# A change to a kernel

A Trainium2 kernel in raw Bass. Each change is traced through the code before it is run; then its result is given, and at the end why.

## The inputs

The reference program's inputs, by name, type and shape:

~~~text
x: float32 [4, 1024, 256]
ctx_1024: float32 [4, 77, 256]
mask_Bx1xS2_bf1: bool [4, 1, 77]
L0_attn_gamma: float32 [256]
L0_attn_w_qkv: float32 [3072, 256]
L0_attn_w_out: float32 [256, 1024]
L0_xattn_Wk: float32 [256, 256]
L0_xattn_bk: float32 [256]
L0_xattn_Wv: float32 [256, 256]
L0_xattn_bv: float32 [256]
L0_xattn_Wq: float32 [256, 256]
L0_xattn_bq: float32 [256]
L0_xattn_Wo: float32 [256, 256]
L0_xattn_bo: float32 [256]
L0_ffn_norm1_w: float32 [256]
L0_ffn_norm2_w: float32 [256]
L0_ffn_Wq: float32 [256, 256]
L0_ffn_Wdkv: float32 [128, 256]
L0_ffn_Wuk: float32 [256, 128]
L0_ffn_Wuv: float32 [256, 128]
L0_ffn_Wo: float32 [256, 256]
L0_ffn_ln_g: float32 [128]
L0_ffn_ln_b: float32 [128]
L0_ffn_gate_w: float32 [4, 256]
L0_ffn_gate_b: float32 [4]
L0_ffn_W1: float32 [4, 1024, 256]
L0_ffn_b1: float32 [4, 1024]
L0_ffn_W2: float32 [4, 256, 1024]
L0_ffn_b2: float32 [4, 256]
~~~

## The kernel

This version passes the check below. Parts that the changes do not touch are left out, as marked.

~~~python
from contextlib import ExitStack
import numpy as np
import concourse.bass as bass
from concourse import mybir
F32 = mybir.dt.float32
BF16 = mybir.dt.bfloat16
I32 = mybir.dt.int32
U32 = mybir.dt.uint32
U8 = mybir.dt.uint8
U16 = mybir.dt.uint16
ALU = mybir.AluOpType
ACT = mybir.ActivationFunctionType
AX = mybir.AxisListType
P = 128
BATCH, T, D = 4, 1024, 256
NT = T // P
KT = D // P
BANK = 512
HEADS, HD = 8, 128
XHEADS, XHD, CTX = 16, 16, 77
# ... lines 21 to 24 left out
EXPERTS, HID = 4, 1024
ROW_TILES = BATCH * NT
MOE_TILES = ROW_TILES + EXPERTS - 1
HK = HID // P
MASKED = -3.0e38
LIST = BATCH * T + P
# ... lines 31 to 33 left out
TURN_SELF, TURN_CROSS, TURN_CROSS_OUT, TURN_LATENT, TURN_NEXT, TURN_LATENT_OUT, TURN_GATE = range(7)
TURNS = 6
PROJ_SELF, PROJ_CROSS, PROJ_LATENT = range(3)
PROJS = 3
NORM_SELF, NORM_CROSS, NORM_LATENT, NORM_KV, NORM_NEXT, NORM_GATE = range(6)
NORMS = 5
HALF = NT // 2
# ... lines 41 to 53 left out
WIDE = 12
CHUNK_BANKS = (0, 1, 2, 6)
# ... lines 56 to 85 left out
def plan_banks():
    taken = {chunk_count(s, TURN_LEAD): chunk_count(s, TAKE_LEAD) + 1 for s in range(CHUNKS)}
    taken |= {turn_count(u, TURN_LEAD): turn_count(u, TAKE_LEAD) + 1 for u in range(len(UNITS))}
    banks, needs, last = [], [], {}
    for m in range(MAX_SLOTS):
        bank = m % 7 if m < WIDE else CHUNK_BANKS[m % 4]
        banks.append(bank)
        needs.append(taken[last[bank]] if bank in last else None)
        last[bank] = m
# ... lines 95 to 108 left out
class Count:
    def __init__(self, base=0):
        self.base, self.n = base, 0
    def __call__(self, more=1):
        self.n += more
        return self.base + self.n
DVE_STEPS, POOL_STEPS, ROUTE_STEPS = 52, 28, 16
def decoder_block(nc, d):
    with ExitStack() as ctx:
        def sb(name, shape, dt=F32):
            return ctx.enter_context(nc.sbuf_tensor(name, shape, dt))
# ... lines 120 to 127 stand in the diff
        ones_f = sb("ones_f", [1, P])
        gamma = sb("gamma", [P, KT])
        norm1 = sb("norm1", [P, KT])
# ... lines 131 to 136 left out
        gate_b = sb("gate_b", [P, EXPERTS])
# ... lines 138 to 146 left out
        xw_v = sb("xw_v", [P, KT, D])
        xw_o = sb("xw_o", [P, KT, D])
        mw_qd = sb("mw_qd", [P, KT, D + LAT])
# ... lines 150 to 156 stand in the diff
            (head_rows, "head_rows"), (rope_q, "rope_q"), (rope_k, "rope_k"), (tile_at, "tile_at"), (list_at, "list_at"),
            (pad_id, "pad_id"),
            (w_out, "w_out"), (xw_q, "xw_q"), (xw_k, "xw_k"), (xw_v, "xw_v"), (xw_o, "xw_o"),
            (mw_qd, "mw_qd"), (mw_kv, "mw_kv"), (mw_o, "mw_o"), (w_gate, "w_gate"),
        ]
        SCATTERS = 16 * NT
        FIRST_CONSTS, CONSTS = 16 * len(first_consts), 16 * (len(consts) + 1)
# ... lines 164 to 168 left out
        rows = sb("rows", [P, NT, D])
# ... lines 170 to 173 left out
        scale = sb("scale", [P, NT])
        scale2 = sb("scale2", [P, NT])
# ... lines 176 to 181 stand in the diff
        c_eps6 = sb("c_eps6", [P, NT])
        c_nhalf = sb("c_nhalf", [P, NT])
# ... lines 184 to 186 left out
        logits = sb("logits", [P, NT, EXPERTS])
        list_end = sb("list_end", [P, EXPERTS])
# ... lines 189 to 197 left out
        neg_max = sb("neg_max", [P, 2, NT])
# ... lines 199 to 261 left out
        late_t = r(KT, T)
        best = r(NT)
        onehot = r(NT, EXPERTS)
        onehot_b = r(NT, EXPERTS, dt=BF16)
        cum = [r(NT, EXPERTS) for _ in range(2)]
        dest_f = r(NT)
        dest = r(NT, dt=U32)
# ... lines 269 to 293 left out
        ps = ctx.enter_context(nc.psum_tensor("ps", [P, 8, BANK], F32))
# ... lines 295 to 306 left out
        turn_done = sem("turn_done")
        turn_taken = sem("turn_taken")
        qk_done = sem("qk_done")
        qk_taken = sem("qk_taken")
        v_done = sem("v_done")
# ... lines 312 to 317 stand in the diff
        pt_done = sem("pt_done")
        pt_taken = sem("pt_taken")
# ... lines 320 to 322 left out
        proj_added = sem("proj_added")
# ... lines 324 to 361 left out
        gate_done = sem("gate_done")
        zeros_out = sem("zeros_out")
        moe_w_in = sem("moe_w_in")
        counts_ready = sem("counts_ready")
        counts_done = sem("counts_done")
        route_step = sem("route_step")
        route_ready = sem("route_ready")
# ... lines 369 to 388 left out
        def _(sp):
# ... lines 390 to 403 left out
            sp.dma_start(d["out"][BATCH * T:BATCH * T + 2 * P, :].rearrange("(a p) n -> p a n", p=P),
                         xp[:, 0:1, :].to_broadcast([P, 2, D])).then_inc(zeros_out, 16)
            def batch_io(b, next_row):
# ... lines 407 to 412 left out
                sp.wait_ge(proj_added, b * (PROJS * NT) + NT)
                load_rows(next_row)
                sp.wait_ge(turn_done, b * (4 * TURNS) + 4 * TURN_NEXT + 4)
# ... lines 416 to 420 left out
            sp.wait_ge(mout_taken, BATCH * 4 * NG)
            sp.wait_ge(turn_taken, (BATCH - 1) * (4 * TURNS) + 4 * TURN_NEXT + 4)
# ... lines 423 to 432 left out
            sp.wait_ge(rows_scattered, SCATTERS * BATCH)
# ... lines 434 to 442 left out
            sp.wait_ge(lists_done, BATCH + 1)
# ... lines 444 to 457 left out
        def _(pool):
# ... lines 459 to 462 left out
            nc.gpsimd.memset(ones_b[:], 1.0).then_inc(consts_made, 1)
# ... lines 464 to 470 left out
            def part(tile, half):
# ... lines 472 to 475 left out
            def self_scales(step, b, use, halves=range(2)):
                for h in halves:
# ... lines 478 to 484 left out
                    nc.gpsimd.tensor_scalar(u, v, float(D) ** 0.5, 1e-12, ALU.mult, ALU.max).then_inc(pool_step, 1)
# ... lines 486 to 488 left out
                    nc.gpsimd.tensor_tensor(part(scale, h), u, part(c_root, h), ALU.mult).then_inc(scales_ready, 1)
            def layer_scales(step, b, use):
                for h in range(2):
                    pool.wait_ge(stats_ready, norm_count(b, use, h))
                    combine(step, part(tmp1, h), part(mv[:, :, 1], h), part(c_eps5, h), ALU.add)
                    nc.gpsimd.tensor_tensor(part(scale, h), part(tmp1, h), part(c_nhalf, h), ALU.pow).then_inc(scales_ready, 1)
            first = Count()
            self_scales(first, 0, NORM_SELF)
            for b in range(0, BATCH):
# ... lines 498 to 500 left out
                pool.wait_ge(rows_ready, b * (TURNS * NT) + (TURN_CROSS + 1) * NT)
                nc.gpsimd.tensor_tensor(xres, xres, bo[:].unsqueeze(1).to_broadcast([P, NT, D]), ALU.add).then_inc(bo_added, 1)
                for h in range(2):
                    var, u, v = part(mv[:, :, 1], h), part(tmp1, h), part(tmp2, h)
                    pool.wait_ge(stats_ready, norm_count(b, NORM_LATENT, h))
                    nc.gpsimd.tensor_scalar(v, var, 1.0 + 1e-6, 1e-6 * 1e-5, ALU.mult, ALU.add).then_inc(pool_step, 1)
                    pool.wait_ge(pool_step, step())
                    nc.gpsimd.tensor_tensor(part(scale2, h), v, part(c_nhalf, h), ALU.pow).then_inc(scales_ready, 1)
                    combine(step, u, var, part(c_eps5, h), ALU.add)
                    nc.gpsimd.tensor_tensor(part(scale, h), u, part(c_nhalf, h), ALU.pow).then_inc(xp_scaled, 1)
                pool.wait_ge(rows_ready, b * (TURNS * NT) + (TURN_LATENT + 1) * NT)
# ... lines 512 to 529 left out
                for h in range(2):
# ... lines 531 to 535 left out
                    nc.gpsimd.tensor_tensor(part(scale, h), u, part(c_nhalf, h), ALU.pow).then_inc(scales_ready, 1)
                assert step.n == POOL_STEPS, ("POOL_STEPS", step.n)
                pool.wait_ge(route_ready, b + 1)
                nc.gpsimd.tensor_tensor(pool_pause[:], c_half[:], c_half[:], ALU.add)
                place = [bass.IndirectOffsetOnAxis(ap=dest[:, t:t + 1], axis=0) for t in range(NT)]
                if b < BATCH - 1:
                    for t in range(NT):
                        pool.wait_ge(max_done, (b + 1) * (HEADS * NT) + SCATTER_AT[t])
                        nc.gpsimd.indirect_dma_start(d["sorted_rows"], place[t], rows[:, t, :], None).then_inc(rows_scattered, 16)
                        nc.gpsimd.indirect_dma_start(d["sorted_res"], place[t], xres_ids[:, t, :], None).then_inc(res_scattered, 16)
                else:
                    for t in range(NT):
                        nc.gpsimd.indirect_dma_start(d["sorted_rows"], place[t], rows[:, t, :], None).then_inc(rows_scattered, 16)
# ... lines 549 to 570 left out
        def _(act):
            act.wait_ge(first_in, FIRST_CONSTS)
            def turn_copy(b, use, dst, vec):
                for n in range(2):
                    for kt in range(KT):
                        i = KT * n + kt
                        act.wait_ge(turn_done, b * (4 * TURNS) + 4 * use + i + 1)
                        nc.scalar.activation(dst[:, kt, n * BANK:(n + 1) * BANK], ps[:, 4 + i, :], ACT.Copy,
                                             scale=vec[:, kt:kt + 1] if vec is not None else 1.0).then_inc(turn_taken, 1)
            turn_copy(0, TURN_SELF, turned_t, gamma)
            for b in range(0, BATCH):
                def take_qkv(h, par, qk=range(4), v=range(2)):
                    for i in qk:
# ... lines 584 to 590 stand in the diff
                                             ps[:, 4 + (4 + i) % 3, :], ACT.Copy).then_inc(v_taken, 1)
                def take_probs(h, part):
                    for u in range((12 * part) // 8, (12 * (part + 1)) // 8):
                        g, kb = (0, u) if u < 4 else (1, u - 4)
                        lo = max(kb - 4 * g, 0) * P
                        act.wait_ge(pt_done, b * (HEADS * 12) + h * 12 + u + 1)
                        if u >= 4:
                            act.wait_ge(pv_done, b * (HEADS * 12) + h * 12 + u - 3)
# ... lines 599 to 604 stand in the diff
                            take_probs(before, t)
                        n = (t + 1) * P
                        buf = 2 * (t % 2)
# ... lines 608 to 614 stand in the diff
                for i in range(0, HEADS // 2 - 1):
                    for u in range(2):
                        self_exps(i * 2 + u + 1, (u + 1) % 2, i * 2 + u)
                        take_qkv(i * 2 + u + 2, u % 2)
                self_exps(HEADS - 1, (HEADS - 1) % 2, HEADS - 2)
                for part in range(8):
                    take_probs(HEADS - 1, part)
                act.wait_ge(consts_in, CONSTS)
                turn_copy(b, TURN_CROSS, turned_t, None)
# ... lines 624 to 631 left out
                for n in range(2):
                    act.wait_ge(lat_turned, b * 2 + n + 1)
                    nc.scalar.activation(lat_t[:, n * BANK:(n + 1) * BANK], ps[:, 6 + n, :], ACT.Identity,
                                         scale=lat_gb[:, 0:1], bias=lat_gb[:, 1:2]).then_inc(lat_taken, 1)
# ... lines 636 to 663 left out
                for n in range(ITEMS + 2):
                    if n < ITEMS:
                        item_exps(n)
                    if n >= 2 and n - 1 in FIRST_ITEM:
# ... lines 668 to 674 stand in the diff
            def take_h(j, par):
                act.wait_ge(eh_done, j * 2 + 1)
                for k in range(4):
                    nc.scalar.activation(h_t[par][:, k, :], ps[:, 1 + 2 * par, k * P:(k + 1) * P], ACT.Relu,
                                         bias=b1_now[par][:, k:k + 1]).then_inc(eh_act, 1)
# ... lines 680 to 686 left out
        def _(pe):
            pe.wait_ge(first_in, FIRST_CONSTS)
            pe.wait_ge(consts_made, MADE)
            def keep_warm(count, bank, width=2):
                for _ in range(count):
                    nc.tensor.matmul(ps[:, bank, 0:width * D], ident[:], w_out[:, 0:width, :].rearrange("p a n -> p (a n)"),
# ... lines 693 to 699 stand in the diff
                for t in range(4 * n, 4 * n + 4):
                    pe.wait_ge(rows_ready, b * (TURNS * NT) + use * NT + t + 1)
                    for kt in range(KT):
                        last = nc.tensor.transpose(ps[:, 4 + KT * n + kt, (t % 4) * P:(t % 4 + 1) * P],
                                                   src[:, t, kt * P:(kt + 1) * P], ident[:])
                        if t % 4 == 3:
                            last.then_inc(turn_done, 1)
# ... lines 707 to 712 stand in the diff
                def turn(use):
                    turn_rows(b, use, rows)
                def turned(use, n):
                    pe.wait_ge(turn_taken, b * (4 * TURNS) + 4 * use + KT * (n + 1))
                def project(use, lhs, rhs, bias=None, turn_use=None):
                    for t in range(NT):
                        if turn_use is not None and t % HALF == 0:
                            turned(turn_use, t // HALF)
                        if t >= 4:
                            pe.wait_ge(proj_added, b * (PROJS * NT) + use * NT + t - 3)
# ... lines 723 to 729 left out
                def project_q(h, par, which=range(4)):
                    for i in which:
                        if i == 3:
                            pe.wait_ge(qk_taken, b * (4 * HEADS) + h * 4 + 1)
# ... lines 734 to 739 left out
                def project_v(h, par, which=range(2)):
                    for i in which:
                        pe.wait_ge(qk_taken, b * (4 * HEADS) + h * 4 + i + 2)
                        for t in range(4):
                            for kt in range(KT):
                                last = nc.tensor.matmul(ps[:, 4 + (4 + i) % 3, t * P:(t + 1) * P],
                                                        turned_t[:, kt, (4 * i + t) * P:(4 * i + t + 1) * P],
                                                        w_head[par][:, kt, 2 * HD:3 * HD],
                                                        start=(kt == 0), stop=(kt == KT - 1))
                        last.then_inc(v_done, 1)
                def scores(h, par, t):
                    n = (t + 1) * P
                    buf = 2 * (t % 2)
                    if t == 0:
                        pe.wait_ge(qk_taken, b * (4 * HEADS) + h * 4 + 4)
                    if not isinstance(h, int) or h * NT + t >= 2:
# ... lines 756 to 767 stand in the diff
                    g, kb = BLOCKS[u]
                    t0 = max(kb, 4 * g)
# ... lines 770 to 772 left out
                    for t in range(t0, 4 * g + 4):
                        last = nc.tensor.transpose(ps[:, 4 + u % 2, (t - 4 * g) * P:(t - 4 * g + 1) * P],
                                                   probs[par][:, TRI[t] + kb * P:TRI[t] + (kb + 1) * P], ident[:])
                    last.then_inc(pt_done, 1)
                def use_probs(h, par, u):
# ... lines 778 to 782 left out
                    nc.tensor.matmul(ps[:, 6 + g, lo:BANK], v_rows[par][:, kb, :], probs_t[u % 4][:, lo:BANK],
                                     start=(kb == 0), stop=True, skip_group_check=True).then_inc(pv_done, 1)
                def products(h, par, part):
                    for u in range((12 * part) // 8, (12 * (part + 1)) // 8):
# ... lines 787 to 789 left out
                    if part == 7:
                        use_probs(h, par, 11)
                def wait_weights(h_pairs, slot):
                    pe.wait_ge(w_in[slot], b * (16 * HEADS // 2) + 16 * h_pairs + 16)
# ... lines 794 to 809 stand in the diff
                        par = (u + 1) % 2
                        for t in range(NT):
# ... lines 812 to 898 left out
                def back(turn_use, src, taken, count):
                    pe.wait_ge(taken, count)
                    for t in range(NT):
                        if t >= 4:
                            pe.wait_ge(rows_ready, b * (TURNS * NT) + turn_use * NT + t - 3)
# ... lines 904 to 1059 left out
                        item_products(n, kb)
                turn_rows(b, TURN_NEXT, self_rows)
                back(TURN_LATENT_OUT, mout_t, mout_taken, b * (NG * 4) + NG * 4)
# ... lines 1063 to 1082 stand in the diff
                return pe.value_load(tile_ei[0:1, bass.ds(j, 1)], min_val=0, max_val=EXPERTS - 1)
            def turn_x(slot, landed):
                pe.wait_ge(ex_in[slot], landed)
                for kt in range(KT):
                    last = nc.tensor.transpose(ps[:, 0, kt * P:(kt + 1) * P], xs_in[slot][:, kt * P:(kt + 1) * P], ident[:])
# ... lines 1088 to 1128 left out
        def _(dve):
# ... lines 1130 to 1137 left out
            def row_stats(step, src, half):
                for t in range(HALF * half, HALF * (half + 1)):
                    last = nc.vector.bn_stats(stats[:, t, :], src[:, t, :])
                finish_stats(step, last, half)
            def normed_rows(b, use, half, src, dst, by, done):
                dve.wait_ge(scales_ready, norm_count(b, use, half))
                for t in range(HALF * half, HALF * (half + 1)):
                    nc.vector.tensor_scalar(dst[:, t, :], src[:, t, :], mv[:, t, 0:1], by[:, t:t + 1],
                                            ALU.subtract, ALU.mult).then_inc(done, 1)
            def self_norm(step, b, use):
                for h in range(2):
# ... lines 1149 to 1154 stand in the diff
            dve.wait_ge(consts_in, CONSTS)
            nc.vector.tensor_copy(list_end[:], list_at[:]).then_inc(dve_step, 1)
            dve.wait_ge(dve_step, first())
            for b in range(0, BATCH):
                step = Count(b * DVE_STEPS + first.n)
                def add_projection(use, src, dst, norm_rows):
                    count = b * (PROJS * NT) + use * NT
                    for t in range(NT):
                        dve.wait_ge(proj_done, count + t + 1)
                        nc.vector.tensor_tensor(dst[:, t, :], src[:, t, :], ps[:, t % 4, 0:D], ALU.add).then_inc(proj_added, 1)
                        if t % HALF >= 1:
                            dve.wait_ge(proj_added, count + t)
                            nc.vector.bn_stats(stats[:, t - 1, :], dst[:, t - 1, :])
                        if t % HALF == HALF - 1:
                            dve.wait_ge(proj_added, count + t + 1)
                            finish_stats(step, nc.vector.bn_stats(stats[:, t, :], dst[:, t, :]), t // HALF)
                        if t == HALF + 1:
                            norm_rows(0)
                    norm_rows(1)
                def tile_max(h, par, t):
# ... lines 1175 to 1183 stand in the diff
                def tile_norm(h, par, t):
                    n = (t + 1) * P
                    dve.wait_ge(inv_done, b * (HEADS * NT) + h * NT + t + 1)
                    nc.vector.tensor_scalar(probs[par][:, TRI[t]:TRI[t] + n], probs[par][:, TRI[t]:TRI[t] + n],
                                            inv_sum[:, par, t:t + 1], None, ALU.mult).then_inc(probs_done, 1)
                def take_out(h, g):
                    dve.wait_ge(pv_done, b * (HEADS * 12) + h * 12 + (4 if g == 0 else 12))
                    dve.wait_ge(consts_made, MADE)
                    nc.vector.tensor_copy(attn_t[:, h, g * BANK:(g + 1) * BANK] if isinstance(h, int) else
                                          attn_t[:, bass.ds(h, 1), g * BANK:(g + 1) * BANK].rearrange("p o n -> p (o n)"),
                                          ps[:, 6 + g, :]).then_inc(out_taken, 1)
                def head(h, par, before):
                    for t in range(NT):
                        tile_max(h, par, t)
# ... lines 1198 to 1209 stand in the diff
                        head(i * 2 + u + 1, (u + 1) % 2, i * 2 + u)
                masked = Count(b * 9)
# ... lines 1212 to 1215 left out
                nc.vector.tensor_scalar(drop, keep, -1.0, 1.0, ALU.mult, ALU.add)
                nc.vector.tensor_reduce(keep_part[:], keep, AX.X, ALU.add).then_inc(mask_step, 1)
                nc.vector.tensor_scalar(bv_kept, bv[:], keep_col[:], None, ALU.mult)
                nc.vector.tensor_copy(xv[:, :, XHD:XHD + 1], keep_col[:].unsqueeze(1).to_broadcast([CTX, XHEADS, 1])).then_inc(mask_step, 1)
# ... lines 1220 to 1223 left out
                for m in range(KT):
                    dve.wait_ge(xkv_done, b * 3 + m + 1)
                    nc.vector.scalar_tensor_tensor(xk_kept[:, m, :], ps[:, m, 0:CTX], bk[:, m:m + 1], keep,
                                                   ALU.add, ALU.mult).then_inc(xkv_taken, 1)
                dve.wait_ge(xkv_done, b * 3 + 3)
                nc.vector.scalar_tensor_tensor(xv[:, :, 0:XHD], ps[0:CTX, 2, 0:D].rearrange("p (h e) -> p h e", h=XHEADS), keep_col[:],
                                               bv_kept.rearrange("p (h e) -> p h e", h=XHEADS), ALU.mult, ALU.add).then_inc(xkv_taken, 1)
                take_out(HEADS - 1, 0)
                dve.wait_ge(xkv_taken, b * 3 + 2)
                nc.vector.tensor_reduce(xk_mean[:], xk_kept, AX.X, ALU.add).then_inc(mask_step, 1)
                take_out(HEADS - 1, 1)
                dve.wait_ge(mask_step, masked())
                nc.vector.tensor_scalar(xk_mean[:], xk_mean[:], keep_part[:], None, ALU.mult).then_inc(mask_step, 1)
                dve.wait_ge(mask_step, masked())
                for m in range(KT):
                    nc.vector.scalar_tensor_tensor(xk_kept[:, m, :], drop, xk_mean[:, m:m + 1], xk_kept[:, m, :],
                                                   ALU.mult, ALU.add).then_inc(mask_step, 1)
                dve.wait_ge(mask_step, masked(2))
                for i in range(2):
                    nc.vector.tensor_scalar(xk_blocks[:, :, i, :], xk_kept, head_rows[:, i:i + 1], None,
                                            ALU.mult).then_inc(xk_made, 1)
                dve.wait_ge(lists_done, b + 1)
                nc.vector.tensor_scalar(xres_ids[:, :, D:D + 2], xres_ids[:, :, D:D + 2], float(T), None, ALU.add).then_inc(dve_step, 1)
# ... lines 1247 to 1249 left out
                for i in range(4):
                    n, m = divmod(i, KT)
                    dve.wait_ge(xq_done, b * 4 + i + 1)
                    nc.vector.tensor_scalar(xq_t[:, m, n * BANK:(n + 1) * BANK], ps[:, i, :], bq[:, m:m + 1],
                                            float(XHD) ** -0.5, ALU.add, ALU.mult).then_inc(xq_taken, 1)
                def cross_out(c, j):
                    dve.wait_ge(xpv_done, b * (2 * NG) + NG * c + j + 1)
                    nc.vector.tensor_copy(xout_t[:, j, c * BANK:(c + 1) * BANK], ps[:, 6 + j % 2, :]).then_inc(xpv_taken, 1)
                for t in range(NT):
# ... lines 1259 to 1261 left out
                    nc.vector.tensor_reduce(neg, s4, AX.X, ALU.max, negate=True).then_inc(xneg_done, 1)
# ... lines 1263 to 1265 left out
                    nc.vector.tensor_tensor(xs[t % 2].rearrange("p (s h) c -> p s h c", s=NG), s4,
                                            neg.unsqueeze(3).to_broadcast([P, NG, GROUP, CTX]), ALU.add).then_inc(xs_taken, 1)
# ... lines 1268 to 1272 left out
                def back_rows(use, inv):
                    def heads(t):
                        return ps[:, t % 4, :].rearrange("p (h e) -> p h e", e=SLOT)
                    for t in range(NT + 1):
# ... lines 1277 to 1279 left out
                        if t >= 1:
                            dve.wait_ge(dve_step, step())
                            nc.vector.tensor_tensor(rows[:, t - 1, :].rearrange("p (h e) -> p h e", e=XHD), heads(t - 1)[:, :, 0:XHD],
                                                    inv[:, t - 1, :].unsqueeze(2).to_broadcast([P, XHEADS, XHD]),
                                                    ALU.mult).then_inc(rows_ready, 1)
# ... lines 1285 to 1290 left out
                nc.vector.tensor_copy(xp_norm[:, 1, :], scale[:]).then_inc(dve_step, 1)
                dve.wait_ge(dve_step, step())
                def rope(dst, bank, table, i):
# ... lines 1294 to 1298 left out
                    nc.vector.tensor_tensor(y, x, cos, ALU.mult).then_inc(dve_step, 1)
                    for a in range(2):
                        sin = table[:, 2 * i:2 * i + 2, MHD + a * half:MHD + (a + 1) * half].unsqueeze(2).to_broadcast(
                            [P, 2, MHEADS, half])
                        nc.vector.tensor_tensor(u[:, :, :, a * half:(a + 1) * half], x[:, :, :, (1 - a) * half:(2 - a) * half], sin,
                                                ALU.mult).then_inc(dve_step, 1)
                def roped(dst, i, turned, taken):
                    dve.wait_ge(dve_step, turned)
# ... lines 1307 to 1315 left out
                for slots, banks, table, done, taken, free in (
                        (q_slots, (2, 3, 4, 5), rope_q, mq_done, mq_taken, None),
                        (k_slots, K_BANK, rope_k, mk_done, mk_taken, mq_taken)):
                    for i in range(NT // 2):
# ... lines 1320 to 1325 left out
                        turned = step(3)
# ... lines 1327 to 1329 left out
                def max_chunk(s):
# ... lines 1331 to 1334 left out
                    for t, c in pieces:
                        n = cols_of(t, c)
                        part = max_part[:, t - HALF, j:j + 1] if t >= HALF else None
# ... lines 1338 to 1340 left out
                        if c < t // 4:
                            last = nc.vector.tensor_reduce(part, scores, AX.X, ALU.max)
                        else:
# ... lines 1344 to 1350 stand in the diff
                def take_max(u):
                    g, q = UNITS[u]
# ... lines 1353 to 1357 left out
                for s in range(CHUNKS):
# ... lines 1359 to 1365 left out
                    if s in XP_AFTER:
                        t = XP_AFTER.index(s)
                        dve.wait_ge(zeros_out, 16)
                        nc.vector.tensor_scalar(xp[:, t, :], xres[:, t, :], xp_norm[:, 0, t:t + 1], xp_norm[:, 1, t:t + 1],
                                                ALU.subtract, ALU.mult)
                take_max(len(UNITS) - 1)
                for h in range(2):
                    normed_rows(b, NORM_NEXT, h, xin, self_rows, scale, rows_ready)
                back_rows(1, minv)
                def gate_rows(h):
                    dve.wait_ge(scales_ready, norm_count(b, NORM_GATE, h))
                    for t in range(HALF * h, HALF * (h + 1)):
                        nc.vector.scalar_tensor_tensor(rows[:, t, :], xp[:, t, :], scale[:, t:t + 1], norm2[:], ALU.mult,
                                                       ALU.mult).then_inc(rows_ready, 1)
# ... lines 1380 to 1435 stand in the diff
                nc.vector.tensor_scalar(pad_row[:, D + i:D + i + 1], pad_id[:], float(BATCH * T + i * P), None, ALU.add).then_inc(table_step, 1)
            nc.vector.tensor_tensor(e_count, list_end[:], list_at[:], ALU.subtract).then_inc(table_step, 1)
            nc.vector.tensor_copy(pad_rowi, list_end[:]).then_inc(table_step, 1)
            dve.wait_ge(table_step, table(5))
            nc.vector.tensor_tensor(e_more, tile_at[:, 0:ROW_TILES].unsqueeze(1).to_broadcast([P, EXPERTS, ROW_TILES]),
                                    e_count.unsqueeze(2).to_broadcast([P, EXPERTS, ROW_TILES]), ALU.is_lt).then_inc(table_step, 1)
            dve.wait_ge(table_step, table())
            nc.vector.tensor_reduce(e_tiles, e_more, AX.X, ALU.add).then_inc(table_step, 1)
            nc.vector.memset(e_start, 0.0).then_inc(table_step, 1)
            dve.wait_ge(table_step, table(2))
            nc.vector.tensor_scalar(e_tiles, e_tiles, float(P), None, ALU.mult).then_inc(table_step, 1)
# ... lines 1447 to 1457 left out
            nc.vector.tensor_tensor(tile_place, tile_at[:].unsqueeze(1).to_broadcast(all_e), e_start.unsqueeze(2).to_broadcast(all_e),
                                    ALU.subtract).then_inc(table_step, 1)
            nc.vector.tensor_scalar(tile_list, tile_e, float(LIST), None, ALU.mult).then_inc(table_step, 1)
            dve.wait_ge(table_step, table(3))
            nc.vector.tensor_tensor(tile_of, tile_list.unsqueeze(1).to_broadcast(all_e), list_at[:].unsqueeze(2).to_broadcast(all_e),
                                    ALU.is_equal).then_inc(table_step, 1)
            nc.vector.tensor_tensor(tile_place, tile_place, e_count.unsqueeze(2).to_broadcast(all_e), ALU.min).then_inc(table_step, 1)
            dve.wait_ge(table_step, table(2))
            nc.vector.tensor_tensor(tile_place, tile_place, list_at[:].unsqueeze(2).to_broadcast(all_e), ALU.add).then_inc(table_step, 1)
            dve.wait_ge(table_step, table())
            nc.vector.tensor_tensor(tile_place, tile_place, tile_of, ALU.mult).then_inc(table_step, 1)
            dve.wait_ge(table_step, table())
            nc.vector.tensor_reduce(tile_row, tile_place.rearrange("p e j -> p j e"), AX.X, ALU.add).then_inc(table_step, 1)
# ... lines 1471 to 1517 left out
def arrange(x, ctx_1024, mask_Bx1xS2_bf1, L0_attn_gamma, L0_attn_w_qkv, L0_attn_w_out, L0_xattn_Wk, L0_xattn_bk,
# ... lines 1519 to 1521 left out
    def bf16_bits(a):
        return (np.ascontiguousarray(a, np.float32).view(np.uint32) >> 16).astype(np.uint16)
# ... lines 1524 to 1526 left out
    a = {
# ... lines 1528 to 1535 left out
        "bv": np.tile(L0_xattn_bv[places], (CTX, 1)),
        "bo": np.tile(L0_xattn_bo, (P, 1)),
        "norm2": np.tile(L0_ffn_norm2_w, (P, 1)),
        "gate_b": np.tile(L0_ffn_gate_b, (P, 1)),
# ... lines 1540 to 1548 left out
        "mw_kv": np.concatenate([L0_ffn_Wuk, L0_ffn_Wuv]).T,
        "mw_o": by_partition(L0_ffn_Wo.T),
        "w_gate": by_partition(L0_ffn_gate_w.T),
# ... lines 1552 to 1555 left out
    freq = (1.0 / np.float32(10000.0) ** (np.arange(half, dtype=np.float32) / np.float32(half))).astype(np.float32)
    ang = np.arange(T, dtype=np.float32)[:, None] * freq[None, :]
    sin, cos = np.sin(ang), np.cos(ang)
    table = np.concatenate([cos, cos, -sin, sin], 1).astype(np.float32).reshape(NT, P, 2 * MHD).transpose(1, 0, 2)
# ... lines 1560 to 1568 stand in the diff
        "rope_k": table,
        "tile_at": np.tile(np.arange(MOE_TILES, dtype=np.float32) * P, (P, 1)),
        "list_at": np.tile(np.arange(EXPERTS, dtype=np.float32) * LIST, (P, 1)),
        "pad_id": np.arange(P, dtype=np.float32)[:, None],
        "row_ids": np.repeat(np.arange(T, dtype=np.float32).reshape(NT, P).T[:, :, None] - T, 2, 2),
    }
    return {k: np.ascontiguousarray(v) for k, v in a.items()}
def kernel(**inputs):
    import concourse.bacc as bacc
    from concourse.bass_utils import run_bass_kernel_spmd
    arrays = arrange(**{k: np.asarray(v) for k, v in inputs.items()})
# ... lines 1580 to 1588 left out
~~~

## The check

Each version is built for the chip and then run in the instruction-level simulator with its race detector on. The run must end, and the outputs must be finite and agree with the reference within bounds. A version can fail by a data race, a semaphore race, a deadlock, NaN or inf, wrong values, a read of memory that it has not written, or a refusal by the build. The simulator fills memory that was never written with NaN and refuses most reads of bytes that still belong to an earlier tile. The race detector takes semaphore waits and drains, with what follows from them, as order. Queue order serves between TensorE's matmuls and transposes, except in the row-tile case below; on another engine it does not order a compute instruction's write after an earlier compute instruction's read, whatever the distance. It also counts as data races, when nothing orders them, two engines on one PSUM bank and 32-partition quadrant, reads included; two matmuls from different row tiles of one tiling mode into one bank and quadrant; and two Pool instructions in which different Q7 cores both read or both write the same 16 partitions, the cores being counted from each operand's start partition. A wait on an engine's compute instruction covers its earlier compute instructions. Most reads of SBUF or PSUM bytes last written under another tensor's name are refused, padding included.

## Change 1, to the kernel above

~~~diff
--- before.py
+++ after.py
@@ -120,8 +120,6 @@
         def sem(name):
             return ctx.enter_context(nc.semaphore(name))
         ident = sb("ident", [P, P])
-        ident_b = sb("ident_b", [P, P], BF16)
-        causal_b = sb("causal_b", [P, P], BF16)
         causal_wide = sb("causal_wide", [P, BANK])
         before_b = sb("before_b", [P, P], BF16)
         ones_b = sb("ones_b", [P, P], BF16)
@@ -150,7 +148,7 @@
         mw_kv = sb("mw_kv", [P, 2 * D])
         mw_o = sb("mw_o", [P, KT, D])
         w_gate = sb("w_gate", [P, KT, EXPERTS])
-        first_consts = [(ident, "ident"), (gamma, "gamma"), (ident_b, "ident_b"), (causal_b, "causal_b")]
+        first_consts = [(ident, "ident"), (gamma, "gamma")]
         consts = [
             (causal_wide, "causal_wide"), (before_b, "before_b"), (norm1, "norm1"), (lat_gb, "lat_gb"), (bq, "bq"),
             (bk, "bk"), (bv, "bv"), (bo, "bo"), (norm2, "norm2"), (gate_b, "gate_b"),
@@ -176,6 +174,7 @@
         tmp1 = sb("tmp1", [P, NT])
         tmp2 = sb("tmp2", [P, NT])
         pause = sb("pause", [P, 1])
+        low_part = sb("low_part", [P, 2])
         pool_pause = sb("pool_pause", [P, NT])
         lists_pause = sb("lists_pause", [P, NT])
         c_eps5 = sb("c_eps5", [P, NT])
@@ -312,6 +311,7 @@
         v_taken = sem("v_taken")
         scores_done = sem("scores_done")
         max_done = sem("max_done")
+        low_done = sem("low_done")
         exp_done = sem("exp_done")
         inv_done = sem("inv_done")
         probs_done = sem("probs_done")
@@ -584,7 +584,7 @@
                         act.wait_ge(qk_done, b * (4 * HEADS) + h * 4 + i + 1)
                         dst = (q_t if i < 2 else k_t)[par][:, (i % 2) * BANK:(i % 2 + 1) * BANK]
                         nc.scalar.activation(dst, ps[:, 4 + i % 3, :], ACT.Copy,
-                                             scale=float(HD) ** -0.5 if i < 2 else 1.0).then_inc(qk_taken, 1)
+                                             scale=-float(HD) ** -0.5 if i < 2 else 1.0).then_inc(qk_taken, 1)
                     for i in v:
                         act.wait_ge(v_done, b * (2 * HEADS) + h * 2 + i + 1)
                         nc.scalar.activation(v_rows[par][:, 4 * i:4 * i + 4, :].rearrange("p t e -> p (t e)"),
@@ -599,6 +599,8 @@
                         nc.scalar.activation(probs_t[u % 4][:, lo:BANK], ps[:, 4 + u % 2, lo:BANK], ACT.Copy).then_inc(pt_taken, 1)
                 def self_exps(h, par, before):
                     for t in range(NT):
+                        if before is None and t == 2 and b > 0:
+                            turn_copy(b - 1, TURN_GATE, late_t, None)
                         if before is None and t >= 2:
                             take_qkv(h + 1, 1 - par, [t - 2] if t < 6 else [], [t - 6] if t >= 6 else [])
                         if before is not None:
@@ -608,7 +610,7 @@
                         act.wait_ge(max_done, b * (HEADS * NT) + h * NT + t + 1)
                         nc.scalar.activation(probs[par][:, TRI[t]:TRI[t] + n],
                                              ps[:, buf:buf + 2, :].rearrange("p a n -> p (a n)")[:, 0:n], ACT.Exp,
-                                             bias=neg_max[:, par, t:t + 1],
+                                             bias=neg_max[:, par, t:t + 1], scale=-1.0,
                                              accum_out=row_sum[:, par, t:t + 1]).then_inc(exp_done, 1)
                 take_qkv(0, 0)
                 self_exps(0, 0, None)
@@ -668,7 +670,7 @@
                         unit_out(n - 2)
                 turn_copy(b, TURN_NEXT, turned_t, gamma)
                 turn_copy(b, TURN_LATENT_OUT, late_t, None)
-                turn_copy(b, TURN_GATE, late_t, None)
+            turn_copy(BATCH - 1, TURN_GATE, late_t, None)
             def take_x(j, par):
                 act.wait_ge(ex_turned, j + 1)
                 nc.scalar.activation(xs_t[par].rearrange("p a n -> p (a n)"), ps[:, 0, 0:KT * P], ACT.Copy).then_inc(ex_taken, 1)
@@ -693,7 +695,7 @@
                                      start=True, stop=True)
             WAITS = {TURN_CROSS: 3, TURN_LATENT: 5, TURN_GATE: 1}
             def turn_half(b, use, src, n):
-                if n == 1 and use in WAITS:
+                if n == 1 and use in WAITS and (use != TURN_GATE or b == BATCH - 1):
                     keep_warm(WAITS[use], 7)
                 if use == TURN_NEXT and n == 1:
                     pe.wait_ge(mout_taken, b * (NG * 4) + NG * 4)
@@ -707,6 +709,20 @@
             def turn_rows(b, use, src):
                 for n in range(2):
                     turn_half(b, use, src, n)
+            def gate_half(b, bank, n):
+                pe.wait_ge(turn_taken, b * (4 * TURNS) + 4 * TURN_GATE + KT * (n + 1))
+                for t in range(HALF * n, HALF * (n + 1)):
+                    for kt in range(KT):
+                        last = nc.tensor.matmul(ps[:, bank, t * EXPERTS:(t + 1) * EXPERTS], late_t[:, kt, t * P:(t + 1) * P],
+                                                w_gate[:, kt, :], start=(kt == 0), stop=(kt == KT - 1))
+                if n == 1:
+                    last.then_inc(gate_done, 1)
+            def count_rows(b):
+                pe.wait_ge(counts_ready, b + 1)
+                oh = onehot_b.rearrange("p t e -> p (t e)")
+                nc.tensor.matmul(ps[:, 7, 0:NT * EXPERTS], before_b[:], oh, start=True, stop=True)
+                nc.tensor.matmul(ps[:, 7, NT * EXPERTS:2 * NT * EXPERTS], ones_b[:], oh, start=True, stop=True,
+                                 skip_group_check=True).then_inc(counts_done, 1)
             turn_rows(0, TURN_SELF, self_rows)
             pe.wait_ge(turn_taken, 4 * TURN_SELF + 4)
             for b in range(0, BATCH):
@@ -756,12 +772,8 @@
                         pe.wait_ge(exp_done, b * (HEADS * NT) + h * NT + t - 1)
                     for c in range(0, n, BANK):
                         m = min(BANK, n - c)
-                        diag = c + m == n
                         last = nc.tensor.matmul(ps[:, buf + c // BANK, 0:m], q_t[par][:, t * P:(t + 1) * P],
                                                 k_t[par][:, c:c + m], start=True, stop=True)
-                        if diag:
-                            last = nc.tensor.matmul(ps[:, buf + c // BANK, m - P:m], ident_b[:], causal_b[:],
-                                                    start=False, stop=True, skip_group_check=True)
                     last.then_inc(scores_done, 1)
                 BLOCKS = [(0, kb) for kb in range(4)] + [(1, kb) for kb in range(8)]
                 def turn_probs(h, par, u):
@@ -794,16 +806,28 @@
                 wait_weights(0, 0)
                 project_q(0, 0)
                 project_v(0, 0)
+                if b > 0:
+                    pe.wait_ge(proj_added, b * (PROJS * NT))
                 scores(0, 0, 0)
                 scores(0, 0, 1)
                 wait_weights(0, 1)
                 pe.wait_ge(v_taken, b * (2 * HEADS) + 2)
+                if b > 0:
+                    turn_rows(b - 1, TURN_GATE, rows)
+                    pe.wait_ge(turn_taken, (b - 1) * (4 * TURNS) + 4 * TURN_GATE + 1)
                 for t in range(2, NT):
                     if t < 6:
                         project_q(1, 1, [t - 2])
                     else:
                         project_v(1, 1, [t - 6])
                     scores(0, 0, t)
+                    if b > 0 and t == 2:
+                        gate_half(b - 1, 7, 0)
+                        gate_half(b - 1, 7, 1)
+                    if b > 0 and t == 4:
+                        count_rows(b - 1)
+                if b > 0:
+                    pe.wait_ge(route_ready, b)
                 for i in range(0, HEADS // 2 - 1):
                     for u in range(2):
                         h = i * 2 + u + 1
@@ -1063,20 +1087,11 @@
                 turned(TURN_NEXT, 1)
                 turn(TURN_LATENT_OUT)
                 project(PROJ_LATENT, [late_t[:, k, :] for k in range(KT)], [mw_o[:, k, :] for k in range(KT)], None, TURN_LATENT_OUT)
-                for t in range(NT):
-                    if t % HALF == 0:
-                        turn_half(b, TURN_GATE, rows, t // HALF)
-                        turned(TURN_GATE, t // HALF)
-                    for kt in range(KT):
-                        last = nc.tensor.matmul(ps[:, 0, t * EXPERTS:(t + 1) * EXPERTS], late_t[:, kt, t * P:(t + 1) * P],
-                                                w_gate[:, kt, :], start=(kt == 0), stop=(kt == KT - 1))
-                last.then_inc(gate_done, 1)
-                keep_warm(2, 6)
-                pe.wait_ge(counts_ready, b + 1)
-                oh = onehot_b.rearrange("p t e -> p (t e)")
-                nc.tensor.matmul(ps[:, 7, 0:NT * EXPERTS], before_b[:], oh, start=True, stop=True)
-                nc.tensor.matmul(ps[:, 7, NT * EXPERTS:2 * NT * EXPERTS], ones_b[:], oh, start=True, stop=True,
-                                 skip_group_check=True).then_inc(counts_done, 1)
+            for n in range(2):
+                turn_half(BATCH - 1, TURN_GATE, rows, n)
+                gate_half(BATCH - 1, 0, n)
+            keep_warm(2, 6)
+            count_rows(BATCH - 1)
             pe.wait_ge(tables_ready, 1)
             pe.wait_ge(moe_w_in, 64)
             def expert_of(j):
@@ -1149,6 +1164,56 @@
                     row_stats(step, xin, h)
                 for h in range(2):
                     normed_rows(b, use, h, xin, self_rows, scale, rows_ready)
+            def route_logits(b, bank, route):
+                dve.wait_ge(gate_done, b + 1)
+                nc.vector.tensor_tensor(logits[:], ps[:, bank, 0:NT * EXPERTS].rearrange("p (t e) -> p t e", t=NT),
+                                        gate_b[:].unsqueeze(1).to_broadcast([P, NT, EXPERTS]), ALU.add).then_inc(route_step, 1)
+                dve.wait_ge(route_step, route())
+                nc.vector.tensor_reduce(best, logits[:], AX.X, ALU.max).then_inc(route_step, 1)
+                dve.wait_ge(route_step, route())
+                nc.vector.tensor_tensor(logits[:], logits[:], best.unsqueeze(2).to_broadcast([P, NT, EXPERTS]),
+                                        ALU.is_equal).then_inc(route_step, 1)
+                dve.wait_ge(route_step, route())
+                nc.vector.memset(pause[:], 0.0)
+                nc.vector.tensor_copy(onehot[:, :, 0], logits[:, :, 0])
+                nc.vector.tensor_copy(best, logits[:, :, 0]).then_inc(route_step, 1)
+                dve.wait_ge(route_step, route())
+                for e in range(1, EXPERTS):
+                    nc.vector.tensor_tensor(onehot[:, :, e], logits[:, :, e], best, ALU.is_gt)
+                    nc.vector.tensor_tensor(best, best, logits[:, :, e], ALU.max).then_inc(route_step, 1)
+                    dve.wait_ge(route_step, route())
+                nc.vector.memset(pause[:], 0.0)
+                nc.vector.tensor_copy(onehot_b, onehot).then_inc(counts_ready, 1)
+            def route_places(b, route):
+                dve.wait_ge(counts_done, b + 1)
+                before = ps[:, 7, 0:NT * EXPERTS].rearrange("p (t e) -> p t e", t=NT)
+                counts = ps[:, 7, NT * EXPERTS:2 * NT * EXPERTS].rearrange("p (t e) -> p t e", t=NT)
+                nc.vector.memset(pause[:], 0.0)
+                nc.vector.tensor_copy(cum[0], counts).then_inc(route_step, 1)
+                dve.wait_ge(route_step, route())
+                cur, shift = 0, 1
+                while shift < NT:
+                    nc.vector.memset(pause[:], 0.0)
+                    nc.vector.tensor_copy(cum[1 - cur][:, 0:shift, :], cum[cur][:, 0:shift, :])
+                    nc.vector.tensor_tensor(cum[1 - cur][:, shift:, :], cum[cur][:, shift:, :], cum[cur][:, 0:NT - shift, :],
+                                            ALU.add).then_inc(route_step, 1)
+                    dve.wait_ge(route_step, route())
+                    cur, shift = 1 - cur, 2 * shift
+                total, other = cum[cur], cum[1 - cur]
+                nc.vector.tensor_tensor(other, total, counts, ALU.subtract).then_inc(route_step, 1)
+                dve.wait_ge(route_step, route())
+                nc.vector.tensor_tensor(other, other, before, ALU.add).then_inc(route_step, 1)
+                dve.wait_ge(route_step, route())
+                nc.vector.tensor_tensor(other, other, list_end[:].unsqueeze(1).to_broadcast([P, NT, EXPERTS]), ALU.add).then_inc(route_step, 1)
+                dve.wait_ge(route_step, route())
+                nc.vector.tensor_tensor(other, other, onehot, ALU.mult)
+                nc.vector.tensor_tensor(list_end[:], list_end[:], total[:, NT - 1, :], ALU.add).then_inc(route_step, 1)
+                dve.wait_ge(route_step, route())
+                nc.vector.tensor_reduce(dest_f, other, AX.X, ALU.add).then_inc(route_step, 1)
+                dve.wait_ge(route_step, route())
+                nc.vector.memset(pause[:], 0.0)
+                nc.vector.tensor_copy(dest, dest_f).then_inc(route_ready, 1)
+                assert route.n == ROUTE_STEPS, ("ROUTE_STEPS", route.n)
             first = Count()
             dve.wait_ge(x_in, 16)
             self_norm(first, 0, NORM_SELF)
@@ -1175,9 +1240,14 @@
                     n = (t + 1) * P
                     buf = 2 * (t % 2)
                     dve.wait_ge(scores_done, b * (HEADS * NT) + h * NT + t + 1)
-                    nc.vector.tensor_reduce(neg_max[:, par, t:t + 1],
-                                            ps[:, buf:buf + 2, :].rearrange("p a n -> p (a n)")[:, 0:n],
-                                            AX.X, ALU.max, negate=True).then_inc(max_done, 1)
+                    if t >= HALF:
+                        nc.vector.tensor_reduce(low_part[:, t % 2:t % 2 + 1], ps[:, buf, :], AX.X, ALU.min).then_inc(low_done, 1)
+                        dve.wait_ge(low_done, b * (HEADS * HALF) + h * HALF + t - HALF + 1)
+                        n -= BANK
+                        buf += 1
+                    nc.vector.tensor_tensor_reduce(ps[:, buf, 0:n], ps[:, buf, 0:n], causal_wide[:, BANK - n:BANK], 1.0,
+                                                   low_part[:, t % 2:t % 2 + 1] if t >= HALF else -MASKED, ALU.add, ALU.min,
+                                                   neg_max[:, par, t:t + 1]).then_inc(max_done, 1)
                 def tile_inv(h, par, t):
                     dve.wait_ge(exp_done, b * (HEADS * NT) + h * NT + t + 1)
                     nc.vector.reciprocal(inv_sum[:, par, t:t + 1], row_sum[:, par, t:t + 1]).then_inc(inv_done, 1)
@@ -1198,12 +1268,17 @@
                         if t > 0:
                             tile_inv(h, par, t - 1)
                             tile_norm(h, par, t - 1)
+                        if before is None and b > 0 and t == 2:
+                            route_logits(b - 1, 7, route)
+                        if before is None and b > 0 and t == 4:
+                            route_places(b - 1, route)
                         if before is not None and t == 5:
                             take_out(before, 0)
                     tile_inv(h, par, NT - 1)
                     tile_norm(h, par, NT - 1)
                     if before is not None:
                         take_out(before, 1)
+                route = Count((b - 1) * ROUTE_STEPS)
                 head(0, 0, None)
                 for i in range(0, HEADS // 2 - 1):
                     for u in range(2):
@@ -1344,7 +1419,7 @@
                             if s >= 2:
                                 dve.wait_ge(ms_taken, b * MAX_SLOTS + chunk_count(s - 2, TAKE_LEAD) + 1)
                             last = nc.vector.tensor_tensor_reduce(max_junk[s % 2][:, at:at + n], scores, causal_wide[:, BANK - n:BANK], 1.0,
-                                                                  part if c == 1 else MASKED, ALU.add, ALU.max,
+                                                                  part if c == 1 else MASKED, ALU.subtract, ALU.max,
                                                                   max_stack[:, unit_of(FIRST_CHUNK, s) % 2, t % 2, j, 0:1])
                         at += n
                     last.then_inc(ms_taken, 1)
@@ -1380,56 +1455,10 @@
                 add_projection(PROJ_LATENT, xp, xp, gate_rows)
                 for t in range(NT):
                     nc.vector.tensor_tensor(xres[:, t, :], xres[:, t, :], xp[:, t, :], ALU.add)
-                route = Count(b * ROUTE_STEPS)
-                dve.wait_ge(gate_done, b + 1)
-                nc.vector.tensor_tensor(logits[:], ps[:, 0, 0:NT * EXPERTS].rearrange("p (t e) -> p t e", t=NT),
-                                        gate_b[:].unsqueeze(1).to_broadcast([P, NT, EXPERTS]), ALU.add).then_inc(route_step, 1)
-                dve.wait_ge(route_step, route())
-                nc.vector.tensor_reduce(best, logits[:], AX.X, ALU.max).then_inc(route_step, 1)
-                dve.wait_ge(route_step, route())
-                nc.vector.tensor_tensor(logits[:], logits[:], best.unsqueeze(2).to_broadcast([P, NT, EXPERTS]),
-                                        ALU.is_equal).then_inc(route_step, 1)
-                dve.wait_ge(route_step, route())
-                nc.vector.memset(pause[:], 0.0)
-                nc.vector.tensor_copy(onehot[:, :, 0], logits[:, :, 0])
-                nc.vector.tensor_copy(best, logits[:, :, 0]).then_inc(route_step, 1)
-                dve.wait_ge(route_step, route())
-                for e in range(1, EXPERTS):
-                    nc.vector.tensor_tensor(onehot[:, :, e], logits[:, :, e], best, ALU.is_gt)
-                    nc.vector.tensor_tensor(best, best, logits[:, :, e], ALU.max).then_inc(route_step, 1)
-                    dve.wait_ge(route_step, route())
-                nc.vector.memset(pause[:], 0.0)
-                nc.vector.tensor_copy(onehot_b, onehot).then_inc(counts_ready, 1)
-                dve.wait_ge(counts_done, b + 1)
-                before = ps[:, 7, 0:NT * EXPERTS].rearrange("p (t e) -> p t e", t=NT)
-                counts = ps[:, 7, NT * EXPERTS:2 * NT * EXPERTS].rearrange("p (t e) -> p t e", t=NT)
-                nc.vector.memset(pause[:], 0.0)
-                nc.vector.tensor_copy(cum[0], counts).then_inc(route_step, 1)
-                dve.wait_ge(route_step, route())
-                cur, shift = 0, 1
-                while shift < NT:
-                    nc.vector.memset(pause[:], 0.0)
-                    nc.vector.tensor_copy(cum[1 - cur][:, 0:shift, :], cum[cur][:, 0:shift, :])
-                    nc.vector.tensor_tensor(cum[1 - cur][:, shift:, :], cum[cur][:, shift:, :], cum[cur][:, 0:NT - shift, :],
-                                            ALU.add).then_inc(route_step, 1)
-                    dve.wait_ge(route_step, route())
-                    cur, shift = 1 - cur, 2 * shift
-                total, other = cum[cur], cum[1 - cur]
-                nc.vector.tensor_tensor(other, total, counts, ALU.subtract).then_inc(route_step, 1)
-                dve.wait_ge(route_step, route())
-                nc.vector.tensor_tensor(other, other, before, ALU.add).then_inc(route_step, 1)
-                dve.wait_ge(route_step, route())
-                nc.vector.tensor_tensor(other, other, list_end[:].unsqueeze(1).to_broadcast([P, NT, EXPERTS]), ALU.add).then_inc(route_step, 1)
-                dve.wait_ge(route_step, route())
-                nc.vector.tensor_tensor(other, other, onehot, ALU.mult)
-                nc.vector.tensor_tensor(list_end[:], list_end[:], total[:, NT - 1, :], ALU.add).then_inc(route_step, 1)
-                dve.wait_ge(route_step, route())
-                nc.vector.tensor_reduce(dest_f, other, AX.X, ALU.add).then_inc(route_step, 1)
-                dve.wait_ge(route_step, route())
-                nc.vector.memset(pause[:], 0.0)
-                nc.vector.tensor_copy(dest, dest_f).then_inc(route_ready, 1)
                 assert step.n == DVE_STEPS, ("DVE_STEPS", step.n)
-                assert route.n == ROUTE_STEPS, ("ROUTE_STEPS", route.n)
+            route = Count((BATCH - 1) * ROUTE_STEPS)
+            route_logits(BATCH - 1, 0, route)
+            route_places(BATCH - 1, route)
             table = Count()
             nc.vector.memset(pad_row[:, 0:D], 0.0).then_inc(table_step, 1)
             for i in range(2):
@@ -1560,9 +1589,7 @@
     upper = np.triu(np.full((P, P), MASKED, np.float32), 1)
     a |= {
         "ident": np.eye(P, dtype=np.float32),
-        "ident_b": bf16_bits(np.eye(P)),
-        "causal_b": bf16_bits(upper),
-        "causal_wide": np.concatenate([np.zeros((P, BANK - P), np.float32), upper], 1),
+        "causal_wide": np.concatenate([np.zeros((P, BANK - P), np.float32), -upper], 1),
         "before_b": bf16_bits(np.triu(np.ones((P, P)), 1)),
         "head_rows": np.tile(np.kron(np.eye(2, dtype=np.float32), np.ones((XHD, 1), np.float32)), (NG, 1)),
         "rope_q": table * np.float32(MHD ** -0.5),
~~~

### Trace

1. Hunks in diff order.
 - `ident_b`, `causal_b` go from SBUF and `first_consts`; `FIRST_CONSTS` becomes 32.
 - `low_part` [P, 2] and semaphore `low_done` are added.
 - `take_qkv` scales q by a negative constant.
 - `self_exps` calls `turn_copy(b - 1, TURN_GATE, late_t, None)` at t == 2 of head 0, and Exp takes `scale=-1.0`. The old copy moves behind the loop for the last batch.
 - `turn_half` limits `keep_warm` (bank 7) for the gate.
 - `gate_half` and `count_rows` are new PE functions, on bank 7 or 0.
 - `scores` loses the mask matmul.
 - PE's head 0 gains a `proj_added` wait, the gate turn (banks 4 to 7), `gate_half`, `count_rows` and a `route_ready` wait.
 - PE's end of batch loses the gate block.
 - DVE gets `route_logits` and `route_places`, called in head 0 and after the loop.
 - `tile_max` uses a min with an in-place mask in PSUM.
 - `max_chunk` uses `ALU.subtract`; `causal_wide` changes sign.

2. Mask arithmetic. Is the sign consistent? PSUM holds -s. `causal_wide` ends in +3e38 above the diagonal, and its slice `BANK - n:BANK` has width n. The min over -s is -max(s), which is `neg_max`. Exp sees `-1.0 * x + neg_max`, that is s - max(s), and at masked places about -3e38, giving 0. For t = 0, n = 128, one bank. For t = 4, n = 640: the low bank is reduced whole, then n = 128 and buf + 1. For t = 7, n = 1024 - 512 = 512. In `max_chunk`, scores - 3e38 equals the old sum. The signs agree.

3. Operand legality of the new reduce. One tensor input is PSUM, the other `causal_wide` is SBUF, so the one-PSUM-input limit holds; the PSUM write is fp32, a 4-byte dtype as the Trainium skill's page on PSUM requires. DVE waits `consts_in` before the batch loop, so `causal_wide` is landed.

4. `low_part` ordering. Writer: `tensor_reduce(...).then_inc(low_done, 1)`; the reader waits `b * (HEADS * HALF) + h * HALF + t - HALF + 1`. For b = 0, h = 0, t = 4 that is 1; t = 7 is 4; h = 1, t = 4 is 5. Each matches. Can t = 6 overwrite column 0 before t = 4 has read it? After `tile_max(5)`, `tile_inv(4)` waits the exp of tile 4, and ACT issued that behind `max_done` of tile 4. So the read is ordered before the write.

5. PSUM in-place write against PE and ACT. ACT's Exp waits `max_done` of tile t; PE's rewrite of the same pair waits `exp_done` of tile t - 2. Both edges enclose the DVE write. Banks 0 to 3 at the start of batch b > 0: the new `pe.wait_ge(proj_added, b * (PROJS * NT))` covers the previous projection's reads.

6. Gate counts. `TURN_GATE` is 6 and `TURNS` is 6, so batch b - 1's gate counts are (b - 1) * 24 + 24 + 1..4. For b = 1 these are 25 to 28, directly before CROSS of batch 1 at 24 + 4 + 1 = 29. On both PE and ACT the gate now comes before CROSS, so the order is monotone. `rows_ready` for the gate of batch 0 runs from 48 + 1 to 56, given by `gate_rows` in batch 0, before DVE reaches head 0 of batch 1.

7. Deadlock question in head 0 at b = 1. PE: scores 0 and 1, gate turn, wait 25, `project_q(1, 1, [0])`, scores 2, `gate_half` twice. ACT: exps 0 and 1, then the four gate copies. DVE: `tile_max(2)`, `tile_norm(1)`, then `route_logits` waiting `gate_done` 1. Each waits only on work already issued by the others. At t = 4 PE waits `counts_ready` after scores 4, and DVE reached that increment in its t = 2 trip. DVE's `route_places` waits `counts_done` after its own t = 4 trip. There is no cycle on the printed lines.

8. Banks of the gate turn. `turn_rows` writes `ps[:, 4 + KT * n + kt, ...]`: n = 0 uses banks 4 and 5, n = 1 uses banks 6 and 7. Earlier readers: q of head 0 in 4, 5, 6, 4, closed by the `qk_taken` wait in scores(0, 0, 0); v in 5 and 6, closed by `v_taken` at b * 16 + 2. Bank 7 was last read by the LATENT_OUT copy, waited in `project`. The turn itself starts on free banks.

9. The banks after the turn. `project_q(1, 1, [0])` writes bank 4 behind the wait for count 25, the copy of bank 4. Index 1 (bank 5) comes at t = 3, after `gate_half(…, 1)` waited 28. Those are covered.

10. Now `gate_half(b - 1, 7, 0)` at t == 2. It waits `4 * TURN_GATE + KT * (n + 1)`, with n = 0: at b = 1 the value is 26. It then issues matmuls into `ps[:, 7, t * EXPERTS:(t + 1) * EXPERTS]` for t = 0..3, columns 0 to 15 of bank 7. Who still holds bank 7? ACT's `turn_copy` reads `ps[:, 4 + i, :]` with i = `KT * n + kt`; i = 3 is bank 7, whole width, and it increments `turn_taken` to 28. Value 26 shows only that banks 4 and 5 were copied. The read of bank 7 may be pending or running.

11. Does any other wait between `turn_rows` and these matmuls cover copy 3? The explicit wait is for 25. The wait in `project_q` printed for i == 3 is not taken for i = 0; lines 734 to 739 are left out, but ACT's next events behind copy 3 are the q copy of head 1, which needs this very projection, and the exp of tile 2, which needs scores 2. `scores(0, 0, 2)` waits `exp_done` at b * 64 + 1, tile 0's exp, which ACT issues before the gate copies. `gate_half(…, 1)` waits 28, but only after the first eight matmuls were issued. Nothing orders them behind ACT's read.

12. Consequence. PE writes bank 7, all four quadrants, while ACT reads it: a write after an unordered read of the same bytes in columns 0 to 15, and two engines on one bank and quadrant. The Trainium skill's PSUM page says such a pair is not arbitrated, and a colliding read gets mostly wrong data. In the old loop the gate wrote bank 0, which the turn does not touch, so the wait for half 0 sufficed there; the last batch still uses bank 0 and stays safe.

13. Remaining places. `count_rows` writes bank 7 after `counts_ready`, behind DVE's read of the logits. The final `pe.wait_ge(route_ready, b)` frees bank 7 before `use_probs`. `dest` and Pool's scatters still follow `route_ready`. Whether `late_t`, `onehot` or `cum` share arena bytes with self-attention buffers is in lines left out, so it stays open.

14. Weighing. Arithmetic, counts and waits hold. The fault met first is in batch 1's head 0: `gate_half(0, 7, 0)` waits 26 where bank 7 needs 28. A detector built on semaphore order should report it on any schedule, ahead of any comparison of values. The forecast is a data race on PSUM bank 7 between PE's gate matmuls and ACT's gate copy.

Verdict before the run: it fails with a data race (chance of passing: 4 in 100).

### Result

The version failed with a data race.

~~~text
PsumBankConflict: PSUM bank conflict (core 0): PE WRITE(ps) and the earlier Activation READ(ps) both use PSUM bank 7, partitions 0-31, and nothing orders them: the earlier instruction is Activation instruction #474 and engine PE is only synchronized with Activation instructions through #472.
Prior Instruction I-2440 : ACT Activation wait:S[turn_done]>=28 out=[dt.float32@arena_set+28672:[[29400, 128], [1, 512]]] in=[dt.float32@ps_set+3584:[[4096, 128], [1, 512]], 0, 1, 0] func=ActivationFunctionType.Copy  update:S[turn_taken]++1
Current Instruction I-8809 :  PE Matmult wait:S[turn_taken]>=26 out=[dt.float32@ps_set+3584:[[4096, 128], [1, 4]]] in=[dt.float32@w_gate_set:[[8, 128], [1, 4]], dt.float32@arena_set+27136:[[29400, 128], [1, 128]]] start_tensor_calc=True stop_tensor_calc=False tile_size=(128, 128) tile_position=(0, 0) 
~~~

## Trying a fix

Step 10 found this fault. PE, at `gate_half(b - 1, 7, 0)`, waits only for `turn_taken` 26; Activation instruction #474 still reads bank 7 and then raises it to 28. PE is synchronized through #472. The first bank 7 write needs count 28, while the last batch's bank 0 does not.

~~~diff
--- before.py
+++ after.py
@@ -823,4 +823,5 @@
                     scores(0, 0, t)
                     if b > 0 and t == 2:
+                        pe.wait_ge(turn_taken, (b - 1) * (4 * TURNS) + 4 * TURN_GATE + 4)
                         gate_half(b - 1, 7, 0)
                         gate_half(b - 1, 7, 1)
~~~

For b = 1 the new wait is for 28, raised by the ACT read of bank 7, so both gate halves follow every gate copy. ACT needs only transposes already issued for it, so no cycle forms. The last batch keeps its waits on bank 0. The main risk is a hidden fault: arena bytes of `late_t` or the routing tiles, now live during head 0, may be shared with attention buffers in lines left out. Chance of passing: 77 in 100.

The patched version passed the check.

The run confirms that count 28 before the first bank 7 write clears the check; the patched version was not run on a chip. The added wait cures the fault. It gives up the overlap of half 0's gate matmuls with the copies of banks 6 and 7, and makes both waits inside `gate_half` redundant for the earlier batches. The moved gate and routing code stays. The forecast's doubt about arena bytes was a guess at left-out lines; no race or wrong value showed.

## Why change 1 failed

Two engines on one PSUM bank and 32-partition quadrant need an order between them even where one or both only read. The rule comes from the check, and the Trainium skill's PSUM page agrees. Before the change the gate matmuls wrote `ps[:, 0, ...]`, a bank that the turn does not use, so the wait per half was enough.

On a chip (not run) an overlap would raise `PSUM_COLLISION`, and by that page colliding reads mostly get wrong data.

The trace in hindsight. Step 10 decided it, and step 11 ruled out any other covering wait. Step 11 argued past left-out lines of `project_q`, and the message, with PE synchronized only through #472, bears it out.

Step 8 holds on a recount of its banks: `ps[:, 4 + i % 3, :]` gives 4, 5, 6, 4 for i = 0 to 3, and v, with `4 + (4 + i) % 3`, uses banks 5 and 6.

Step 13 left the sharing of `late_t`, `onehot` and `cum` open. The patched version keeps those uses and passed, which settles that doubt for the simulator only.

To carry over. When matmuls are moved to another PSUM bank, check that the waits before the first of them cover every earlier access of another engine to that bank in the same quadrants, and not only the copies that fill its input half.
